# A change to a kernel

A Trainium2 kernel in raw Bass. Each change is traced through the code before it is run; then its result is given, and at the end why.

## The inputs

From the reference program:

~~~python
kernel_name = 'mk_conv_preact_d4_conv_nhwc128_46fb7a'
~~~

The reference program's inputs, by name, type and shape:

~~~text
x: float32 [16, 64, 64, 128]
L0_conv_w_qkv: float32 [128, 384]
L0_conv_w_out: float32 [128, 128]
L0_conv_b_out: float32 [128]
L0_conv_g_ln: float32 [128]
L0_conv_b_ln: float32 [128]
L1_conv_w1: float32 [128, 128, 16, 2]
L1_conv_w2: float32 [128, 128, 16, 2]
L1_conv_ff_w0: float32 [128, 512]
L1_conv_ff_b0: float32 [512]
L1_conv_ff_w1: float32 [512, 128]
L1_conv_ff_b1: float32 [128]
L1_conv_ln_g: float32 [128]
L1_conv_ln_b: float32 [128]
L2_conv_in_proj_w: float32 [512, 128]
L2_conv_conv_w: float32 [256, 1, 3, 3]
L2_conv_conv_b: float32 [256]
L2_conv_x_proj_w: float32 [4, 40, 256]
L2_conv_dt_proj_w: float32 [4, 256, 8]
L2_conv_dt_proj_b: float32 [4, 256]
L2_conv_A_logs: float32 [1024, 16]
L2_conv_Ds: float32 [1024]
L2_conv_norm_g: float32 [256]
L2_conv_norm_b: float32 [256]
L2_conv_out_proj_w: float32 [128, 256]
L3_conv_w1: float32 [4, 32, 32]
L3_conv_dw: float32 [3, 3, 1, 128]
L3_conv_in_proj_w: float32 [256, 128]
L3_conv_conv1d_w: float32 [128, 3]
L3_conv_conv1d_b: float32 [128]
L3_conv_x_proj_w: float32 [24, 128]
L3_conv_dt_proj_w: float32 [128, 8]
L3_conv_dt_proj_b: float32 [128]
L3_conv_A_log: float32 [128, 8]
L3_conv_D_param: float32 [128]
L3_conv_out_proj_w: float32 [128, 128]
L3_conv_gamma: float32 [128]
L3_conv_beta: float32 [128]
L3_conv_w2: float32 [4, 32, 32]
L3_conv_wout: float32 [4, 32, 32]
~~~

## The kernel

This version passes the check below. Parts that the changes do not touch are left out, as marked.

~~~python
import numpy as np
import concourse.bass as bass
from concourse import mybir
from contextlib import ExitStack
LAYERS = 4
P = 128
HW = 64
L = HW * HW
NT = 512
NCH = L // NT
ROWS = NT // HW
PW = HW + 2
MODES = 16
HEADS, DH = 4, 32
KDIR = 4
SN = 16
SN3 = 8
# ... lines 18 to 50 left out
def program(nc, x_in, consts, d, out):
    fp32, bf16 = mybir.dt.float32, mybir.dt.bfloat16
    ALU, ACT, AXX = mybir.AluOpType, mybir.ActivationFunctionType, mybir.AxisListType.X
    MUL, ADD, SUB, MAX = ALU.mult, ALU.add, ALU.subtract, ALU.max
    B = x_in.shape[0]
    ctx = ExitStack()
    with ctx:
# ... lines 58 to 63 left out
        def sample_sem(name):
            s = sem(name)
            persistent.append(s)
            return s
        X = sb("X", L)
        XN = sb("XN", PW * PW)
        BIG1 = sb("BIG1", 2 * L + 8)
        BIG2 = sb("BIG2", 2 * L)
        WORK = sb("WORK", 14848)
        CST = sb("CST", NCONST)
        WK = sb("WK", P); WQV = sb("WQV", 2 * P); WO0 = sb("WO0", P)
        FW0 = sb("FW0", 4 * P); FW1 = sb("FW1", 4 * P)
        WZ2 = sb("WZ2", 2 * P); TAP2 = sb("TAP2", 9 * 2 * P); WO2 = sb("WO2", 2 * P)
        XP2 = sb("XP2", KDIR * 2 * 104); DTW2 = sb("DTW2", KDIR * 2 * P)
        DTB2 = sb("DTB2", KDIR * 2); AN2 = sb("AN2", KDIR * 2 * SN)
        BD1 = sb("BD1", P); TAP3 = sb("TAP3", 9 * P); WU3 = sb("WU3", P); TAPU3 = sb("TAPU3", 3 * P)
        WZ3 = sb("WZ3", P); XP3 = sb("XP3", 104); DTW3 = sb("DTW3", P); DTB3 = sb("DTB3", 1)
        AN3 = sb("AN3", SN3); WO3 = sb("WO3", P); W23 = sb("W23", P); WOUT3 = sb("WOUT3", P)
        SEL = sb("SEL", 32 * P, bf16)
        VEC = sb("VEC", 64)
        SM = sb("SM", 64)
        GST = sb("GST", NCH * 6)
# ... lines 86 to 92 stand in the diff
        EYE = cst["eye"]
        PS = ctx.enter_context(nc.psum_tensor("PS", [P, 8, NT], fp32))
        def bank(i):
            return PS[:, i, :]
        XNF = XN[:, 0:L]
        XN3 = XN[:, :].rearrange("p (h w) -> p h w", w=PW)
        def xn_tap(j, t):
            r, c = ROWS * j + t // 3, t % 3
            return XN3[:, r:r + ROWS, c:c + HW]
        def xn_mid(j):
            return xn_tap(j, 4)
        def ch(j, w=NT):
            return slice(j * w, (j + 1) * w)
        KC = BIG1[:, 0:L]
        KT = BIG1[:, L:2 * L]
        VT = WORK[:, 0:L]
        QT = WORK[:, L:2 * L]
        QC = WORK[:, 2 * L:3 * L]
# ... lines 111 to 113 left out
        T0 = 3 * L
        SQ = [WORK[:, T0 + NT * i:T0 + NT * (i + 1)] for i in range(2)]
        RS = [WORK[:, T0 + NT * i:T0 + NT * (i + 1)] for i in (2, 3)]
        LV = WORK[:, T0 + 4 * NT:T0 + 5 * NT]
        SPEC = BIG2[:, :].rearrange("p (x y r o) -> p x y r o", x=2, y=MODES, r=2)
        HF = BIG1[:, 0:L]
        XT = [WORK[:, NT * i:NT * (i + 1)] for i in range(2)]
        S1 = [a.rearrange("p (y b m) -> p y b m", y=MODES, b=3)
              for a in (BIG1[:, L:L + 3 * 1024], WORK[:, 1024:4096])]
        FS = [WORK[:, L + 2048 * i:L + 2048 * (i + 1)] for i in range(2)]
        FT = [WORK[:, 2 * L + 2048 * i:2 * L + 2048 * (i + 1)] for i in range(2)]
        H1 = [WORK[:, 2048 * i:2048 * (i + 1)] for i in range(2)]
        TB = [sb(f"TB{i}", NT, bf16) for i in range(2)]
        class Scan:
            def __init__(s, tag, halves, states, dirs, at, u0, y0, xp, dtw, dtb, an, hst, d0):
                s.tag, s.halves, s.states, s.dirs = tag, halves, states, dirs
                (s.p_xp, s.p_c1, s.p_r1, s.p_c2, s.p_r2, s.p_c3, s.p_dt, s.p_sp, s.p_cb, s.p_du) = at
                w = halves * NT
                at_col = [0]
                def take(n):
                    at_col[0] += n
                    return WORK[:, at_col[0] - n:at_col[0]]
                s.A = [take(w) for _ in range(2)]
                s.Bq = [take(w) for _ in range(4)]
                s.DT = [take(w) for _ in range(2)]
# ... lines 139 to 145 stand in the diff
                s.split_cast = sample_sem(tag + "_split_cast")
# ... lines 147 to 153 stand in the diff
                s.c_bcast = sample_sem(tag + "_c_bcast")
                s.decay = sample_sem(tag + "_decay")
                s.drive = sample_sem(tag + "_drive")
                s.scanned = sample_sem(tag + "_scanned")
                s.carried = sample_sem(tag + "_carried")
                s.weighed = sample_sem(tag + "_weighed")
                s.summed = sample_sem(tag + "_summed")
                s.y_taken = sample_sem(tag + "_y_taken")
            def cols(s, big, start, k, pos):
                v = big[:, start:start + s.halves * L]
                if k % 2 == 0:
                    return v.rearrange("p (d l) -> p d l", l=L)[:, :, bass.ds(pos * NT, NT)]
                return v.rearrange("p (d h w) -> p d w h", h=HW, w=HW)[:, :, bass.ds(pos * ROWS, ROWS), :]
            def like(s, ap, k):
                if k % 2 == 0:
                    return ap.rearrange("p (d l) -> p d l", l=NT)
                return ap.rearrange("p (d w h) -> p d w h", w=ROWS, h=HW)
# ... lines 171 to 187 stand in the diff
                return
            e.wait_ge(s, v)
        Z2 = BIG1[:, :2 * L].rearrange("p (d l) -> p d l", l=L)
        Y2 = BIG2[:, :].rearrange("p (d l) -> p d l", l=L)
        Q2 = [WORK[:, 1024 * i:1024 * (i + 1)].rearrange("p (d l) -> p d l", l=NT) for i in range(2)]
        R2 = [WORK[:, 2048 + NT * i:2048 + NT * (i + 1)] for i in range(2)]
        LV2 = WORK[:, 3072:3584]
        X1 = BIG1[:, 0:L + 2]
        X2G = BIG1[:, 0:L]
        U3 = BIG1[:, L + 4:2 * L + 4]
        Y3 = BIG2[:, 0:L]
        Z3 = BIG2[:, L:2 * L]
        weights_in = sem("weights_in"); zeroed = sem("zeroed"); vec_setup = sem("vec_setup")
        act_setup = sem("act_setup"); pe_setup = sem("pe_setup"); vec_ready = sem("vec_ready")
        sample_done = sem("sample_done"); next_sample = sem("next_sample")
        x_loaded = sample_sem("x_loaded"); spec_loaded = sample_sem("spec_loaded"); x_stored = sample_sem("x_stored")
# ... lines 204 to 230 left out
        XP2v = XP2[:, :].rearrange("p (k d c) -> p k d c", k=KDIR, d=2)
        LOADS = [(CST[:, :], consts), (VEC[:, 0:len(names)], d["vecs"]), (WK[:, :], d["wk"]), (WQV[:, :], d["wqv"]),
# ... lines 233 to 235 left out
                 (DTW2[96:96 + RANK, :], d["dtw2"]), (DTB2[:, :], d["dtb2"]), (AN2[:, :], d["al2"]),
                 (TAP3[:, :], d["dw3"].partition_broadcast(P)), (WU3[:, :], d["inpu3"]), (WZ3[:, :], d["inpz3"]),
                 (TAPU3[:, :], d["cw3"].partition_broadcast(P)), (DTW3[96:96 + RANK, :], d["dtw3"]),
                 (DTB3[:, :], d["dtb3"]), (AN3[:, :], d["al3"]), (WO3[:, :], d["wo3"]), (XP3[:, 96:104], d["xdt3"])]
# ... lines 240 to 243 left out
        BLOCKS += [(XP3[:, 32 * r:32 * r + 2 * SN3], d["xbc3"]) for r in range(3)]
        NLOADS = 16 * (len(LOADS) + len(BLOCKS))
        @block.sync
        def _(e):
# ... lines 248 to 253 left out
            with e.Fori(0, B) as b:
                e.dma_start(X[:, :], x_in[bass.ds(b, 1), :, :].rearrange("o p l -> (o p) l")).then_inc(x_loaded, 16)
                e.dma_start(BIG2[:, 0:L], d["spec1"]).then_inc(spec_loaded, 16)
                e.dma_start(BIG2[:, L:2 * L], d["spec2"]).then_inc(spec_loaded, 16)
                e.wait_ge(x_added, NCH * LAYERS)
                e.dma_start(out[bass.ds(b, 1), :, :].rearrange("o p l -> (o p) l"), X[:, :]).then_inc(x_stored, 16)
                e.wait_ge(x_stored, 16)
                e.wait_ge(sample_done, 4)
                for s in persistent + [sample_done]:
                    e.sem_clear(s)
                e.sem_inc(next_sample, 1)
        def meet(e, b):
            e.sem_inc(sample_done, 1)
            e.wait_ge(next_sample, b + 1)
        @block.gpsimd
        def _(e):
            for t in (BD1, W23, WOUT3):
                nc.gpsimd.memset(t[:, :], 0.0).then_inc(zeroed, 1)
# ... lines 272 to 284 stand in the diff
                        after(e, S.b_copied, N, k, c, n + 1)
                        after(e, S.summed, N, k, c, n - 3)
                        q = S.Bq[n % 4].rearrange("p (d l) -> p d l", l=NT)
# ... lines 288 to 295 stand in the diff
                if LAYERS > 2:
                    e.wait_ge(gn_stats, 3)
                    nc.gpsimd.memset(XN3[:, 0, :], 0.0).then_inc(frame_zero, 1)
                    nc.gpsimd.memset(XN3[:, PW - 1, :], 0.0).then_inc(frame_zero, 1)
                    edge = XN[:, PW - 1:PW - 1 + (PW - 1) * PW].rearrange("p (h w) -> p h w", w=PW)[:, :, 0:2]
                    e.wait_ge(frame_zero, 2)
                    nc.gpsimd.memset(edge, 0.0).then_inc(frame_zero, 1)
                    scan(S2)
                    for j in range(NCH):
                        e.wait_ge(y_norm, j + 1)
                        e.wait_ge(z_act, 2 * NCH)
                        nc.gpsimd.tensor_tensor(Y2[:, :, ch(j)], Y2[:, :, ch(j)], Z2[:, :, ch(j)], MUL).then_inc(y_gated, 1)
                if LAYERS > 3:
                    e.wait_ge(y_gated, NCH)
                    e.wait_ge(y_out, NCH)
                    nc.gpsimd.memset(X1[:, 0:2], 0.0).then_inc(pad3, 1)
                    scan(S3)
                    for j in range(NCH):
                        e.wait_ge(S3.y_taken, j + 1)
                        e.wait_ge(z3_act, NCH)
                        nc.gpsimd.tensor_tensor(Y3[:, ch(j)], Y3[:, ch(j)], Z3[:, ch(j)], MUL).then_inc(g3_gated, 1)
# ... lines 317 to 319 left out
        def _(e):
            def mm(o, w, r, start=True, stop=True):
                return nc.tensor.matmul(o, w, r, start=start, stop=stop)
            def group_norm(layer):
                e.wait_ge(gn_stats, layer + 1)
                mm(bank(7)[:, 0:1], cst["grp"], SM[:, 0:1]).then_inc(gn_mean, 1)
                e.wait_ge(gn_var, layer + 1)
                mm(bank(7)[:, 1:2], cst["grp"], SM[:, 4:5]).then_inc(gn_gvar, 1)
# ... lines 328 to 342 left out
            def block0():
# ... lines 344 to 356 left out
                def context(g):
                    e.wait_ge(kT_copied, g + 1)
                    for t in range(4 * g, 4 * g + 4):
                        r = mm(bank(6)[:, 0:P], VT[:, ch(t, P)], KT[:, ch(t, P)], t == 0, t == L // P - 1)
# ... lines 361 to 382 left out
            def block1():
                e.wait_ge(spec_loaded, 32)
                for x in range(2):
# ... lines 386 to 397 left out
                    for g in range(NCH):
# ... lines 399 to 401 left out
                        for i in range(4):
                            t = 4 * g + i
                            tile = XNF[:, ch(t, P)] if x == 0 else XNF[:, t:L:HW // 2]
# ... lines 405 to 442 left out
                    for f in range(4):
                        if j:
                            e.wait_ge((h_reluA, h_reluV)[f // 2], 2 * (j - 1) + f % 2 + 1)
                        mm(bank(4 + f), FW0[:, ch(f, P)], HF[:, ch(j)]).then_inc(h_proj, 1)
                def project(j):
                    if j == 0:
                        hidden(0)
                    if j + 1 < NCH:
                        hidden(j + 1)
                    e.wait_ge(h_reluA, 2 * j + 2)
                    e.wait_ge(h_reluV, 2 * j + 2)
                    for f in range(4):
                        r = mm(bank(j % 2), FW1[:, ch(f, P)], H1[j % 2][:, ch(f)], f == 0, f == 3)
                    return r
                tail(1, project)
            def scan(S):
# ... lines 459 to 465 stand in the diff
                        wt = S.XP[:, 104 * (w * k + h):104 * (w * k + h + 1)]
                        r = mm(S.like(bank(6), k)[0:104, 0] if k % 2 else bank(6)[0:104, :], wt, src[:, h], h == 0, h == w - 1)
                    r.then_inc(S.rows_ready, 1)
# ... lines 469 to 475 stand in the diff
                        .then_inc(S.dt_raw, 1)
                def bcast_b(k, c, par, n):
                    after(e, S.split_cast, 4, k, c, 4)
                    after(e, S.b_copied, N, k, c, n - 1)
                    mm(bank(4 + n % 2), SEL[0:96, ch(n, P)], TB[par][0:96, :]).then_inc(S.b_bcast, 1)
                def bcast_c(k, c, par, n):
# ... lines 482 to 490 stand in the diff
                                f(*nxt, 1 - par, n + ahead - N)
                        after(e, S.weighed, N, k, c, n + 1)
                        if n == 0:
                            after(e, S.y_taken, 1, k, c, 0)
                        for h in range(w):
                            r = mm(bank(h), EYE, S.Bq[n % 4][:, ch(h)], n == 0, n == N - 1)
                        r.then_inc(S.summed, 1)
                        if nxt and n == S.p_xp:
                            rows(*nxt, 1 - par)
                        if nxt and n == S.p_dt:
                            for h in range(w):
                                steps(*nxt, h)
                rows(0, 0, 0)
                for h in range(w):
# ... lines 505 to 512 stand in the diff
                for j in range(NCH):
                    for h in range(2):
                        c = 2 * j + h
                        if c >= 4:
                            e.wait_ge(conv_act, c - 3)
                        for t in range(9):
                            r = mm(bank(c % 4), TAP2[:, 256 * t + P * h:256 * t + P * (h + 1)], xn_tap(j, t), t == 0, t == 8)
                        r.then_inc(conv_done, 1)
                e.wait_ge(conv_act, 2 * NCH)
                scan(S2)
                e.wait_ge(S2.y_taken, KDIR * NCH)
                for j in range(NCH):
                    for h in range(2):
                        c = 2 * j + h
                        if c >= 2:
# ... lines 528 to 554 left out
            def block3():
# ... lines 556 to 562 left out
                for j in range(NCH):
# ... lines 564 to 566 left out
                    for t in range(3):
                        r = mm(bank(2 + j % 2), TAPU3[:, ch(t, P)], X1[:, NT * j + t:NT * j + t + NT], t == 0, t == 2)
                    r.then_inc(u3_proj, 1)
                for j in range(NCH):
                    if j >= 2:
                        e.wait_ge(z3_act, j - 1)
                    mm(bank(4 + j % 2), WZ3[:, :], X1[:, NT * j + 2:NT * j + 2 + NT]).then_inc(z3_proj, 1)
# ... lines 574 to 578 left out
                scan(S3)
# ... lines 580 to 582 left out
                e.wait_ge(S3.y_taken, NCH)
# ... lines 584 to 591 left out
            mm(bank(7)[:, 0:1], cst["cen"], vec["b_out"])
            mm(bank(7)[:, 1:2], cst["cen"], vec["ffb1"]).then_inc(pe_setup, 1)
            e.wait_ge(vec_ready, 1)
            with e.Fori(0, B) as b:
# ... lines 596 to 600 left out
        def _(e):
            chain = [0]
            chain_sem = [act_setup]
            def act(o, i, f, **k):
                return nc.scalar.activation(o, i, f, **k)
# ... lines 606 to 609 left out
            def group_norm(layer):
                e.wait_ge(gn_gvar, layer + 1)
                link(act(SM[:, 6:7], bank(7)[:, 1:2], ACT.Ln, bias=vec["eps"]))
                act(SM[:, 7:8], SM[:, 6:7], ACT.Exp, scale=-0.5).then_inc(gn_rstd, 1)
            def tail(layer, bias):
                base = NCH * layer
                def rstd(j):
# ... lines 617 to 619 left out
                    link(act(LV, bank(2 + j % 2), ACT.Ln, bias=vec["eps"]))
                    if j >= 2:
                        e.wait_ge(x_added, base + j - 1)
                    act(RS[j % 2], LV, ACT.Exp, scale=-0.5).then_inc(t_rstd, 1)
                for j in range(NCH):
# ... lines 625 to 627 left out
                    act(SQ[j % 2], bank(j % 2), ACT.Square, bias=bias).then_inc(t_sq, 1)
# ... lines 629 to 631 left out
            def block0():
# ... lines 633 to 640 left out
                act(KC, KC, ACT.Exp, bias=KMX[:, 9:10], accum_out=KMX[:, 10:11]).then_inc(k_exp, 1)
# ... lines 642 to 647 left out
                tail(0, vec["b_out_c"])
            def block1():
                def spectra(x, q):
# ... lines 651 to 658 left out
                    act(o, ps, ACT.Copy, scale=-1.0).then_inc(f_specn, 1)
# ... lines 660 to 672 left out
                def relu(j):
                    for f in range(2):
# ... lines 675 to 677 left out
                        act(H1[j % 2][:, ch(f)], bank(4 + f), ACT.Relu, bias=vec[f"ffb0_{f}"]).then_inc(h_reluA, 1)
                base = NCH
                def square(j):
# ... lines 681 to 683 left out
                    act(SQ[j % 2], bank(j % 2), ACT.Square, bias=vec["ffb1_c"]).then_inc(t_sq, 1)
                def rstd(j):
# ... lines 686 to 688 left out
                    link(act(LV, bank(2 + j % 2), ACT.Ln, bias=vec["eps"]))
                    if j >= 2:
                        e.wait_ge(x_added, base + j - 1)
                    act(RS[j % 2], LV, ACT.Exp, scale=-0.5).then_inc(t_rstd, 1)
                relu(0)
                for j in range(NCH):
                    if j + 1 < NCH:
                        relu(j + 1)
                    square(j)
                    if j:
                        rstd(j - 1)
                rstd(NCH - 1)
            def scan(S):
                w, N = S.halves, S.states
                def split(k, c, par, part):
                    if part == 0:
                        after(e, S.rows_ready, 1, k, c, 1)
                        after(e, S.b_bcast, N, k, c, -N)
                        after(e, S.c_bcast, N, k, c, -N)
                        act(TB[par][0:96, :], bank(6)[0:96, :], ACT.Copy).then_inc(S.split_cast, 1)
                        act(S.R[96:96 + RANK, :], bank(6)[96:96 + RANK, :], ACT.Copy).then_inc(S.split_cast, 1)
                    else:
# ... lines 711 to 731 stand in the diff
                        elif nxt:
                            copy_b(*nxt, 0)
                        if nxt and n == S.p_c1:
                            split(*nxt, 1 - par, 0)
                        if nxt and n == S.p_c2:
                            split(*nxt, 1 - par, 1)
# ... lines 738 to 744 stand in the diff
                            r = act(S.A[n % 2][:, ch(h)], S.DT[par][:, ch(h)], ACT.Exp, scale=S.AN[:, col:col + 1])
# ... lines 746 to 752 stand in the diff
                split(0, 0, 0, 2)
                for h in range(w):
                    softplus(0, 0, h)
                copy_b(0, 0, 0)
                S.chunks(e, body)
            def exp_and_log():
                e.preload_act_table_set("natural_log_exp_and_others")
            def block2():
                for j in range(NCH):
                    for h in range(2):
                        c = 2 * j + h
                        e.wait_ge(conv_done, c + 1)
                        act(BIG1[:, h * L + j * NT:h * L + (j + 1) * NT], bank(c % 4), ACT.Silu,
                            bias=vec[f"cb{h}"]).then_inc(conv_act, 1)
                exp_and_log()
                e.wait_ge(conv_act, 2 * NCH)
                scan(S2)
                e.wait_ge(S2.du_ready, KDIR * NCH)
# ... lines 771 to 780 left out
                def rstd(j):
# ... lines 782 to 784 left out
                    link(act(LV2, bank(2 + j % 2), ACT.Ln, bias=vec["eps"], scale=0.5))
                    if j >= 2:
                        e.wait_ge(y_norm, j - 1)
                    act(R2[j % 2], LV2, ACT.Exp, scale=-0.5).then_inc(y_rstd, 1)
# ... lines 789 to 793 left out
            def block3():
                for j in range(NCH):
                    e.wait_ge(c3_done, j + 1)
                    act(X1[:, 2 + j * NT:2 + (j + 1) * NT], bank(j % 2), ACT.Silu).then_inc(c3_act, 1)
                for j in range(NCH):
                    e.wait_ge(u3_proj, j + 1)
                    act(U3[:, ch(j)], bank(2 + j % 2), ACT.Silu, bias=vec["cb3"]).then_inc(u3_act, 1)
# ... lines 801 to 807 left out
                scan(S3)
                base = 2 * NCH
                def rstd(j):
# ... lines 811 to 813 left out
                    link(act(LV, bank(2 + j % 2), ACT.Ln, bias=vec["eps"]))
                    if j >= 2:
                        e.wait_ge(g3_fused, j - 1)
                    act(RS[j % 2], LV, ACT.Exp, scale=-0.5).then_inc(t_rstd, 1)
# ... lines 818 to 827 left out
            for t in (AN2, AN3):
                link(act(t[:, :], t[:, :], ACT.Exp))
                link(act(t[:, :], t[:, :], ACT.Copy, scale=-1.0))
            with e.Fori(0, B) as b:
# ... lines 832 to 838 left out
        def _(e):
# ... lines 840 to 846 left out
            def group_norm(layer):
# ... lines 848 to 854 left out
                V.bn_aggr(SM[:, 0:2], GST[:, :]).then_inc(gn_stats, 1)
                e.wait_ge(gn_mean, layer + 1)
                link(V.tensor_copy(SM[:, 5:6], bank(7)[:, 0:1]))
                link(V.tensor_sub(SM[:, 2:3], SM[:, 0:1], SM[:, 5:6]))
                link(V.tensor_tensor(SM[:, 3:4], SM[:, 2:3], SM[:, 2:3], MUL))
                V.tensor_tensor(SM[:, 4:5], SM[:, 3:4], SM[:, 1:2], ADD).then_inc(gn_var, 1)
                e.wait_ge(gn_rstd, layer + 1)
                link(V.tensor_tensor(SM[:, 8:9], SM[:, 5:6], SM[:, 7:8], MUL))
                for h in range(2):
                    o, i = XNF[:, ch(h, L // 2)], X[:, ch(h, L // 2)]
# ... lines 865 to 867 left out
                    V.tensor_scalar(o, i, SM[:, 7:8], SM[:, 8:9], MUL, SUB).then_inc(xn_ready, 1)
            def tail(layer, bias, g, b):
                for j in range(NCH):
                    e.wait_ge(t_rstd, NCH * layer + j + 1)
                    t = RS[j % 2]
                    V.scalar_tensor_tensor(t, bank(j % 2), bias, t, ADD, MUL).then_inc(t_norm, 1)
                    e.wait_ge(t_norm, NCH * layer + j + 1)
                    link(V.tensor_scalar(t, t, g, b, MUL, ADD))
                    V.tensor_tensor(X[:, ch(j)], X[:, ch(j)], t, ADD).then_inc(x_added, 1)
            def block0():
# ... lines 878 to 882 left out
                V.tensor_scalar(KMX[:, 9:10], KMX[:, 8:9], -1.0, None, MUL).then_inc(k_shift, 1)
                for g in range(2 * NCH):
# ... lines 885 to 888 left out
                    V.tensor_tensor(QT[:, ch(g, 256)].rearrange("p (t h d) -> p t h d", t=2, d=DH), q,
                                    m.unsqueeze(3).to_broadcast([P, 2, HEADS, DH]), SUB).then_inc(q_shifted, 1)
                for i in range(4):
# ... lines 892 to 896 left out
                    V.tensor_tensor(q, q, s.unsqueeze(2).to_broadcast([P, 32, DH]), MUL).then_inc(q_norm, 1)
# ... lines 898 to 901 left out
                V.tensor_tensor(CT, bank(6)[:, 0:P], cst["head"], MUL).then_inc(ctx_masked, 1)
# ... lines 903 to 905 left out
                V.tensor_scalar(M2S, bank(6)[:, P:2 * P], KMX[:, 11:12], float(DH) ** -0.5, MUL, MUL).then_inc(m2_ready, 1)
                tail(0, vec["b_out_c"], vec["g0"], vec["b0"])
            def block1():
# ... lines 909 to 931 left out
                for x in range(2):
                    for j in range(NCH):
# ... lines 934 to 936 left out
                        else:
# ... lines 938 to 940 left out
                            V.tensor_tensor(h, h, w3(bank(2 + j % 2), a=ROWS), ADD).then_inc(f_sum, 1)
                def relu(j):
                    for f in range(2, 4):
                        e.wait_ge(h_proj, 4 * j + f + 1)
                        if j >= 2:
                            e.wait_ge(t_proj, NCH + j - 1)
                        V.tensor_scalar(H1[j % 2][:, ch(f)], bank(4 + f), vec[f"ffb0_{f}"], 0.0, ADD, MAX).then_inc(h_reluV, 1)
                relu(0)
                for j in range(NCH):
                    if j + 1 < NCH:
                        relu(j + 1)
                    e.wait_ge(t_rstd, NCH + j + 1)
                    t = RS[j % 2]
                    V.scalar_tensor_tensor(t, bank(j % 2), vec["ffb1_c"], t, ADD, MUL).then_inc(t_norm, 1)
                    e.wait_ge(t_norm, NCH + j + 1)
                    link(V.tensor_scalar(t, t, vec["g1"], vec["b1"], MUL, ADD))
                    V.tensor_tensor(X[:, ch(j)], X[:, ch(j)], t, ADD).then_inc(x_added, 1)
            def scan(S):
                w, N = S.halves, S.states
                def rest(k, c, par, part):
                    after(e, S.split_cast, 4, k, c, 3 if part else 1)
# ... lines 962 to 980 stand in the diff
                    y = S.cols(BIG2, S.y0, k, pos)
                    if k == 0:
                        u = S.cols(BIG1, S.u0, k, pos)
                        for h in range(w):
                            dd = vec[f"Dt{h}" if w == 2 else "Dp3"]
                            r = V.scalar_tensor_tensor(y[:, h], u[:, h], dd, bank(h), MUL, ADD)
                        r.then_inc(S.y_taken, 1)
                    else:
                        if k == 1:
                            after(e, S.y_taken, 1, k, 0, 0)
                        ps = PS[:, 0:w, :]
# ... lines 992 to 1011 stand in the diff
                        if isinstance(c, int) and c == NCH - 1:
# ... lines 1013 to 1040 stand in the diff
                def centre(j):
                    e.wait_ge(y_mean, j + 1)
                    y = Y2[:, :, ch(j)]
                    for h in range(2):
                        r = V.scalar_tensor_tensor(Y2[:, h, ch(j)], bank(j % 2), -0.5, Y2[:, h, ch(j)], MUL, ADD)
                    r.then_inc(y_cent, 1)
                def add(j):
                    e.wait_ge(y_out, j + 1)
                    V.tensor_tensor(X[:, ch(j)], X[:, ch(j)], bank(6 + j % 2), ADD).then_inc(x_added, 1)
                centre(0)
                for j in range(NCH):
                    if j + 1 < NCH:
                        centre(j + 1)
                    e.wait_ge(y_rstd, j + 1)
                    e.wait_ge(y_sq, j + 1)
                    y = Y2[:, :, ch(j)]
                    link(V.tensor_tensor(y, y, R2[j % 2].unsqueeze(1).to_broadcast([P, 2, NT]), MUL))
                    for h in range(2):
                        r = V.tensor_scalar(Y2[:, h, ch(j)], Y2[:, h, ch(j)], vec[f"ng{h}"], vec[f"nb{h}"], MUL, ADD)
# ... lines 1060 to 1063 left out
            def block3():
                scan(S3)
                for j in range(NCH):
                    e.wait_ge(t_rstd, 2 * NCH + j + 1)
                    t = RS[j % 2]
                    V.tensor_tensor(t, bank(j % 2), t, MUL).then_inc(t_norm, 1)
                    e.wait_ge(t_norm, 2 * NCH + j + 1)
                    link(V.tensor_scalar(t, t, vec["gam3"], vec["bet3"], MUL, ADD))
                    e.wait_ge(z3_act, 2 * NCH)
                    V.tensor_tensor(Y3[:, ch(j)], t, X2G[:, ch(j)], MUL).then_inc(g3_fused, 1)
                for j in range(NCH):
                    e.wait_ge(g3_out, j + 1)
                    V.tensor_tensor(X[:, ch(j)], X[:, ch(j)], bank(4 + j % 2), ADD).then_inc(x_added, 1)
            e.wait_ge(weights_in, NLOADS)
            def centre_rows(t):
                link(V.reduce_sum(SM[:, 10:11], t, AXX))
                link(V.tensor_scalar(SM[:, 11:12], SM[:, 10:11], -1.0 / P, None, MUL))
                link(V.tensor_scalar(t, t, SM[:, 11:12], None, ADD))
# ... lines 1082 to 1084 left out
            for h in range(2):
                link(V.tensor_tensor(vec[f"Dt{h}"], vec[f"D{h}"], vec[f"D{h + 2}"], ADD))
                link(V.tensor_tensor(vec[f"Dt{h}"], vec[f"Dt{h}"], vec[f"D{h + 4}"], ADD))
                link(V.tensor_tensor(vec[f"Dt{h}"], vec[f"Dt{h}"], vec[f"D{h + 6}"], ADD))
            for t, wt, n in ((TAP2, BIG1[:, 0:256], 9), (TAP3, BD1[:, :], 9), (TAPU3, WU3[:, :], 3)):
                wide = wt.unsqueeze(1).to_broadcast([P, n, wt.shape[1]])
                link(V.tensor_tensor(w3(t[:, :], a=n), w3(t[:, :], a=n), wide, MUL))
            e.wait_ge(pe_setup, 1)
            link(V.tensor_copy(vec["b_out_c"], bank(7)[:, 0:1]))
            V.tensor_copy(vec["ffb1_c"], bank(7)[:, 1:2]).then_inc(vec_ready, 1)
            e.wait_ge(vec_ready, 1)
            with e.Fori(0, B) as b:
                chain[0], chain_sem[0] = 0, dve_chain
                for layer, run in enumerate((block0, block1, block2, block3)[:LAYERS]):
                    group_norm(layer)
                    run()
                e.wait_ge(x_added, NCH * LAYERS)
                meet(e, b)
def kernel(**inputs):
    import concourse.bacc as _bacc
    from concourse.bass_utils import run_bass_kernel_spmd as _run
    a = {n: np.asarray(v) for n, v in inputs.items()}
    x = a["x"]
    B = x.shape[0]
    col = lambda v: v.reshape(P, 1)
    q, k, v = np.split(a["L0_conv_w_qkv"], 3, axis=1)
    Ds = a["L2_conv_Ds"].reshape(KDIR * 2, P)
    fill = lambda c: np.full((P, 1), c, np.float32)
    cols = [a["L0_conv_b_out"], fill(0), a["L0_conv_g_ln"], a["L0_conv_b_ln"], a["L1_conv_ff_b1"], fill(0),
# ... lines 1114 to 1120 stand in the diff
    halves = lambda w: w.reshape(*w.shape[:-1], 2, P)
    weights = {
        "vecs": np.concatenate([col(c) for c in cols], 1),
        "wk": k, "wqv": np.concatenate([q, v], 1), "wo0": a["L0_conv_w_out"],
        "spec1": a["L1_conv_w1"].transpose(0, 2, 3, 1).reshape(P, -1),
        "spec2": a["L1_conv_w2"].transpose(0, 2, 3, 1).reshape(P, -1),
        "ffw0": a["L1_conv_ff_w0"], "ffw1": a["L1_conv_ff_w1"].reshape(4, P, P).transpose(1, 0, 2),
        "inpx": ip2[:, :2 * P], "inpz": ip2[:, 2 * P:],
        "cw2": a["L2_conv_conv_w"].reshape(2 * P, 9).T.reshape(-1),
        "wo2": a["L2_conv_out_proj_w"].T.reshape(2, P, P).transpose(1, 0, 2).reshape(P, -1),
        "dtw2": a["L2_conv_dt_proj_w"].transpose(2, 0, 1).reshape(RANK, -1),
        "dtb2": a["L2_conv_dt_proj_b"].reshape(KDIR * 2, P).T,
        "al2": a["L2_conv_A_logs"].reshape(KDIR * 2, P, SN).transpose(1, 0, 2).reshape(P, -1),
        "xdt2": xp[..., :RANK], "xbc2": xp[..., RANK:],
        "dw3": a["L3_conv_dw"].reshape(-1), "inpu3": ip3[:, :P], "inpz3": ip3[:, P:],
        "cw3": a["L3_conv_conv1d_w"].T.reshape(-1), "dtw3": a["L3_conv_dt_proj_w"].T,
# ... lines 1137 to 1143 left out
    sources = {"x": x.reshape(B, L, P).transpose(0, 2, 1), "consts": shape_constants(), **weights}
# ... lines 1145 to 1148 left out
    out = nc.dram_tensor("out_0_dram", (B, P, L), mybir.dt.float32, kind="ExternalOutput").ap()
# ... lines 1150 to 1152 left out
~~~

## The check

Each version is built for the chip and then run in the instruction-level simulator with its race detector on. The run must end, and the outputs must be finite and agree with the reference within bounds. A version can fail by a data race, a semaphore race, a deadlock, NaN or inf, wrong values, a read of memory that it has not written, or a refusal by the build. The simulator fills memory that was never written with NaN and refuses most reads of bytes that still belong to an earlier tile. The race detector takes semaphore waits and drains, with what follows from them, as order. Queue order serves between TensorE's matmuls and transposes, except in the row-tile case below; on another engine it does not order a compute instruction's write after an earlier compute instruction's read, whatever the distance. It also counts as data races, when nothing orders them, two engines on one PSUM bank and 32-partition quadrant, reads included; two matmuls from different row tiles of one tiling mode into one bank and quadrant; and two Pool instructions in which different Q7 cores both read or both write the same 16 partitions, the cores being counted from each operand's start partition. A wait on an engine's compute instruction covers its earlier compute instructions. Most reads of SBUF or PSUM bytes last written under another tensor's name are refused, padding included.

## Change 1, to the kernel above

~~~diff
--- before.py
+++ after.py
@@ -86,7 +86,7 @@
         HST2 = sb("HST2", 2 * SN); HST3 = sb("HST3", SN3)
         names = ["b_out", "b_out_c", "g0", "b0", "ffb1", "ffb1_c", "g1", "b1", "ffb0_0", "ffb0_1", "ffb0_2",
                  "ffb0_3", "cb0", "cb1", "ng0", "ng1", "nb0", "nb1", "D0", "D1", "D2", "D3", "D4", "D5", "D6",
-                 "D7", "Dt0", "Dt1", "cb3", "Dp3", "gam3", "bet3", "eps", "one", "eps1", "zero"]
+                 "D7", "Dt0", "Dt1", "cb3", "Dp3", "gam3", "bet3", "eps", "one", "mhalf", "edge"]
         vec = {n: VEC[:, i:i + 1] for i, n in enumerate(names)}
         vcol = {n: i for i, n in enumerate(names)}
         cst = {n: CST[:, a:b] for n, (a, b) in CONST_COLS.items()}
@@ -139,7 +139,7 @@
                 s.DU = [take(w) for _ in range(2)]
                 s.Bs = [take(NT) for _ in range(2)]
                 s.R = take(NT)
-                s.TA, s.E, s.LE, s.RL = (take(NT) for _ in range(4))
+                s.TA, s.E, s.LE, s.RL, s.MK = (take(NT) for _ in range(5))
                 s.u0, s.y0 = u0, y0
                 s.XP, s.DTW, s.DTB, s.AN, s.HST, s.D = xp, dtw, dtb, an, hst, d0
                 s.rows_ready = sample_sem(tag + "_rows_ready")
@@ -147,7 +147,8 @@
                 s.split_rest = sample_sem(tag + "_split_rest")
                 s.dt_raw = sample_sem(tag + "_dt_raw")
                 s.softplus = sample_sem(tag + "_softplus")
-                s.dt_steps = sample_sem(tag + "_dt_steps")
+                s.log_steps = sample_sem(tag + "_log_steps")
+                s.dt_sum = sample_sem(tag + "_dt_sum")
                 s.du_ready = sample_sem(tag + "_du_ready")
                 s.b_bcast = sample_sem(tag + "_b_bcast")
                 s.b_copied = sample_sem(tag + "_b_copied")
@@ -171,17 +172,16 @@
             def position(s, k, c):
                 return c if k < 2 else c * -1 + (NCH - 1)
             def chunks(s, e, body):
-                def pair(k, c, after):
-                    body(k, c, 0, (k, c + 1))
-                    body(k, c + 1, 1, after)
+                def pair(k, c, before, after):
+                    body(k, c, 0, before, (k, c + 1))
+                    body(k, c + 1, 1, (k, c), after)
                 for k in range(s.dirs):
-                    if k == 0:
-                        pair(0, 0, (0, 2))
-                    with e.Fori(1 if k == 0 else 0, NCH // 2 - 1) as i:
-                        pair(k, 2 * i, (k, 2 * i + 2))
-                    pair(k, NCH - 2, (k + 1, 0) if k + 1 < s.dirs else None)
-        S2 = Scan("s2", 2, SN, KDIR, (2, 3, 4, 5, 6, 7, 8, 9, 10, 13), 0, 0, XP2, DTW2, DTB2, AN2, HST2, None)
-        S3 = Scan("s3", 1, SN3, 1, (0, 1, 1, 2, 2, 3, 3, 4, 4, 5), L + 4, 0, XP3, DTW3, DTB3, AN3, HST3, None)
+                    pair(k, 0, (k - 1, NCH - 1) if k else None, (k, 2))
+                    with e.Fori(1, NCH // 2 - 1) as i:
+                        pair(k, 2 * i, (k, 2 * i - 1), (k, 2 * i + 2))
+                    pair(k, NCH - 2, (k, NCH - 3), (k + 1, 0) if k + 1 < s.dirs else None)
+        S2 = Scan("s2", 2, SN, KDIR, (1, 3, 4, 6, 7, 9, 5, 7, 8, 14), 0, 0, XP2, DTW2, DTB2, AN2, HST2, None)
+        S3 = Scan("s3", 1, SN3, 1, (0, 2, 2, 4, 4, 6, 2, 4, 5, 7), L + 4, 0, XP3, DTW3, DTB3, AN3, HST3, None)
         def after(e, s, per_chunk, k, c, off):
             v = c * per_chunk + (k * NCH * per_chunk + off)
             if isinstance(v, int) and v <= 0:
@@ -272,13 +272,17 @@
             nc.gpsimd.memset(XP3[:, 0:96], 0.0).then_inc(zeroed, 1)
             def scan(S):
                 w, N = S.halves, S.states
+                def make_dt(k, c, par, h):
+                    after(e, S.log_steps, 3 * w, k, c, 3 * h + 3)
+                    after(e, S.decay, N, k, c, -N)
+                    nc.gpsimd.tensor_tensor(S.DT[par][:, ch(h)], S.LE, S.RL, ADD).then_inc(S.dt_sum, 1)
                 def make_du(k, c, par):
-                    after(e, S.dt_steps, 4 * w, k, c, 4 * w)
+                    after(e, S.dt_sum, w, k, c, w)
                     after(e, S.drive, N, k, c, -N)
                     pos = S.position(k, c)
                     nc.gpsimd.tensor_tensor(S.like(S.DU[par], k), S.like(S.DT[par], k), S.cols(BIG1, S.u0, k, pos),
                                             MUL).then_inc(S.du_ready, 1)
-                def body(k, c, par, nxt):
+                def body(k, c, par, prv, nxt):
                     for n in range(N):
                         if n == 0:
                             after(e, S.du_ready, 1, k, c, 1)
@@ -288,8 +292,14 @@
                         u = S.DU[par].rearrange("p (d l) -> p d l", l=NT)
                         nc.gpsimd.tensor_tensor(q, u, S.Bs[n % 2].unsqueeze(1).to_broadcast([P, w, NT]),
                                                 MUL).then_inc(S.drive, 1)
+                        if nxt and n == S.p_cb + 1:
+                            make_dt(*nxt, 1 - par, 0)
+                        if nxt and w == 2 and n == S.p_cb + 5:
+                            make_dt(*nxt, 1 - par, 1)
                         if nxt and n == S.p_du:
                             make_du(*nxt, 1 - par)
+                for h in range(w):
+                    make_dt(0, 0, 0, h)
                 make_du(0, 0, 0)
                 S.chunks(e, body)
             with e.Fori(0, B) as b:
@@ -459,7 +469,7 @@
                 w, N = S.halves, S.states
                 def rows(k, c, par):
                     after(e, S.split_rest, 2, k, c, 0)
-                    after(e, S.softplus, 4 * w, k, c, 0)
+                    after(e, S.softplus, 6 * w, k, c, 0)
                     pos = S.position(k, c)
                     src = S.cols(BIG1, S.u0, k, pos)
                     for h in range(w):
@@ -469,7 +479,7 @@
                 def steps(k, c, h):
                     after(e, S.split_cast, 4, k, c, 2)
                     if h == 0:
-                        after(e, S.softplus, 4 * w, k, c, 0)
+                        after(e, S.softplus, 6 * w, k, c, 0)
                     else:
                         after(e, S.split_rest, 2, k, c, 1)
                     mm(bank(7 - h), S.DTW[96:96 + RANK, P * (w * k + h):P * (w * k + h + 1)], S.R[96:96 + RANK, :])\
@@ -482,9 +492,9 @@
                     after(e, S.split_cast, 4, k, c, 4)
                     after(e, S.weighed, N, k, c, n - 1)
                     mm(bank(2 + n % 2), SEL[0:96, ch(N + n, P)], TB[par][0:96, :]).then_inc(S.c_bcast, 1)
-                def body(k, c, par, nxt):
+                def body(k, c, par, prv, nxt):
                     for n in range(N):
-                        for f, ahead in ((bcast_b, 3), (bcast_c, 1)):
+                        for f, ahead in ((bcast_b, 4), (bcast_c, 2)):
                             if n + ahead < N:
                                 f(k, c, par, n + ahead)
                             elif nxt:
@@ -505,8 +515,10 @@
                     steps(0, 0, h)
                 bcast_b(0, 0, 0, 0)
                 bcast_b(0, 0, 0, 1)
+                bcast_c(0, 0, 0, 0)
+                bcast_c(0, 0, 0, 1)
                 bcast_b(0, 0, 0, 2)
-                bcast_c(0, 0, 0, 0)
+                bcast_b(0, 0, 0, 3)
                 S.chunks(e, body)
             def block2():
                 e.wait_ge(frame_zero, 3)
@@ -711,21 +723,23 @@
                         after(e, S.split_rest, 2, k, c, part)
                         act(TB[par][0:96, :], S.R[0:96, :], ACT.Copy).then_inc(S.split_cast, 1)
                 def softplus(k, c, h):
-                    own = lambda i: after(e, S.softplus, 4 * w, k, c, 4 * h + i)
+                    own = lambda i: after(e, S.softplus, 6 * w, k, c, 6 * h + i)
                     bias = S.DTB[:, w * k + h:w * k + h + 1]
                     after(e, S.dt_raw, w, k, c, h + 1)
-                    after(e, S.dt_steps, 4 * w, k, c, 4 * h)
+                    after(e, S.dt_sum, w, k, c, h)
                     act(S.TA, bank(7 - h), ACT.Abs, bias=bias).then_inc(S.softplus, 1)
                     own(1)
                     act(S.E, S.TA, ACT.Exp, scale=-1.0).then_inc(S.softplus, 1)
                     own(2)
+                    act(S.TA, S.E, ACT.Identity, bias=vec["mhalf"], scale=1.0 / 3).then_inc(S.softplus, 1)
+                    act(S.MK, S.E, ACT.Relu, bias=vec["edge"], scale=-1.0).then_inc(S.softplus, 1)
                     act(S.LE, S.E, ACT.Ln, bias=vec["one"]).then_inc(S.softplus, 1)
                     act(S.RL, bank(7 - h), ACT.Relu, bias=bias).then_inc(S.softplus, 1)
                 def copy_b(k, c, n):
                     after(e, S.b_bcast, N, k, c, n + 1)
                     after(e, S.drive, N, k, c, n - 1)
                     act(S.Bs[n % 2], bank(4 + n % 2), ACT.Copy).then_inc(S.b_copied, 1)
-                def body(k, c, par, nxt):
+                def body(k, c, par, prv, nxt):
                     for n in range(N):
                         if n + 1 < N:
                             copy_b(k, c, n + 1)
@@ -738,7 +752,7 @@
                         if nxt and n == S.p_c3:
                             split(*nxt, 1 - par, 2)
                         if n == 0:
-                            after(e, S.dt_steps, 4 * w, k, c, 4 * w)
+                            after(e, S.dt_sum, w, k, c, w)
                         after(e, S.scanned, N, k, c, n - 1)
                         for h in range(w):
                             col = (w * k + h) * N + n
@@ -746,7 +760,7 @@
                         r.then_inc(S.decay, 1)
                         if nxt and n == S.p_sp:
                             softplus(*nxt, 0)
-                        if nxt and w == 2 and n == S.p_sp + 2:
+                        if nxt and w == 2 and n == S.p_sp + 4:
                             softplus(*nxt, 1)
                 split(0, 0, 0, 0)
                 split(0, 0, 0, 1)
@@ -962,19 +976,15 @@
                     src = bank(6)[0:96, :] if part == 0 else S.R[0:96, :]
                     V.scalar_tensor_tensor(S.R[0:96, :], TB[par][0:96, :], cst["m1" if part == 0 else "m2"][0:96, :],
                                            src, MUL, ADD).then_inc(S.split_rest, 1)
-                def make_dt(k, c, par, h):
-                    own = lambda i: after(e, S.dt_steps, 4 * w, k, c, 4 * h + i)
-                    after(e, S.softplus, 4 * w, k, c, 4 * h + 4)
-                    after(e, S.decay, N, k, c, -N)
-                    V.tensor_scalar(S.TA, S.E, 1.0, -1.0, ADD, ADD).then_inc(S.dt_steps, 1)
+                def log_small(k, c, h):
+                    own = lambda i: after(e, S.log_steps, 3 * w, k, c, 3 * h + i)
+                    after(e, S.softplus, 6 * w, k, c, 6 * h + 6)
+                    V.tensor_tensor(S.TA, S.TA, S.E, MUL).then_inc(S.log_steps, 1)
                     own(1)
-                    V.tensor_tensor(S.TA, S.E, S.TA, SUB).then_inc(S.dt_steps, 1)
+                    V.scalar_tensor_tensor(S.TA, S.TA, 1.0, S.E, ADD, MUL).then_inc(S.log_steps, 1)
                     own(2)
-                    V.tensor_tensor(S.TA, S.TA, S.LE, ADD).then_inc(S.dt_steps, 1)
-                    own(3)
-                    if h == 0:
-                        after(e, S.du_ready, 1, k, c, -1)
-                    V.tensor_tensor(S.DT[par][:, ch(h)], S.TA, S.RL, ADD).then_inc(S.dt_steps, 1)
+                    V.memset(SM[:, 12:13], 0.0)
+                    V.copy_predicated(S.LE, S.MK.bitcast(mybir.dt.uint32), S.TA).then_inc(S.log_steps, 1)
                 def take_y(k, c):
                     after(e, S.summed, N, k, c, N)
                     pos = S.position(k, c)
@@ -992,20 +1002,22 @@
                         if k % 2:
                             ps = ps.rearrange("p d (w h) -> p d w h", h=HW)
                         V.tensor_tensor(y, y, ps, ADD).then_inc(S.y_taken, 1)
-                def body(k, c, par, nxt):
+                def states(k, c, n):
+                    after(e, S.decay, N, k, c, n + 1)
+                    after(e, S.drive, N, k, c, n + 1)
+                    after(e, S.carried, N, k, c, n + 1 - N)
+                    q = S.Bq[n % 4]
+                    for h in range(w):
+                        a, b = S.A[n % 2][:, ch(h)], q[:, ch(h)]
+                        if k >= 2:
+                            a, b = a[:, ::-1], b[:, ::-1]
+                        first = k == 0 and isinstance(c, int) and c == 0
+                        r = V.tensor_tensor_scan(b, a, b, 0.0 if first else S.HST[:, w * n + h:w * n + h + 1], MUL, ADD)
+                    r.then_inc(S.scanned, 1)
+                def body(k, c, par, prv, nxt):
                     rev = k >= 2
                     for n in range(N):
-                        after(e, S.decay, N, k, c, n + 1)
-                        after(e, S.drive, N, k, c, n + 1)
-                        after(e, S.carried, N, k, c, n + 1 - N)
                         q = S.Bq[n % 4]
-                        for h in range(w):
-                            a, b = S.A[n % 2][:, ch(h)], q[:, ch(h)]
-                            if rev:
-                                a, b = a[:, ::-1], b[:, ::-1]
-                            first = k == 0 and isinstance(c, int) and c == 0
-                            r = V.tensor_tensor_scan(b, a, b, 0.0 if first else S.HST[:, w * n + h:w * n + h + 1], MUL, ADD)
-                        r.then_inc(S.scanned, 1)
                         after(e, S.scanned, N, k, c, n + 1)
                         last = 0 if rev else NT - 1
                         ends = q.rearrange("p (d l) -> p d l", l=NT)[:, :, last]
@@ -1013,28 +1025,32 @@
                             V.memset(S.HST[:, w * n:w * n + w], 0.0).then_inc(S.carried, 1)
                         else:
                             V.tensor_copy(S.HST[:, w * n:w * n + w], ends).then_inc(S.carried, 1)
+                        if n + 1 < N:
+                            states(k, c, n + 1)
+                        elif nxt:
+                            states(*nxt, 0)
                         after(e, S.c_bcast, N, k, c, n + 1)
                         after(e, S.carried, N, k, c, n + 1)
                         qv = q.rearrange("p (d l) -> p d l", l=NT)
                         V.tensor_tensor(qv, qv, bank(2 + n % 2).unsqueeze(1).to_broadcast([P, w, NT]), MUL)\
                             .then_inc(S.weighed, 1)
-                        if n == 0 and par == 1:
-                            take_y(k, c - 1)
+                        if n == 0 and prv:
+                            take_y(*prv)
                         if nxt and n == S.p_r1:
                             rest(*nxt, 1 - par, 0)
                         if nxt and n == S.p_r2:
                             rest(*nxt, 1 - par, 1)
                         if nxt and n == S.p_cb:
-                            make_dt(*nxt, 1 - par, 0)
-                        if nxt and w == 2 and n == S.p_cb + 2:
-                            make_dt(*nxt, 1 - par, 1)
-                    if par == 1:
-                        take_y(k, c)
+                            log_small(*nxt, 0)
+                        if nxt and w == 2 and n == S.p_cb + 4:
+                            log_small(*nxt, 1)
                 rest(0, 0, 0, 0)
                 rest(0, 0, 0, 1)
                 for h in range(w):
-                    make_dt(0, 0, 0, h)
+                    log_small(0, 0, h)
+                states(0, 0, 0)
                 S.chunks(e, body)
+                take_y(S.dirs - 1, NCH - 1)
             def block2():
                 scan(S2)
                 e.wait_ge(S2.y_taken, KDIR * NCH)
@@ -1114,7 +1130,7 @@
             a["L1_conv_ln_g"], a["L1_conv_ln_b"], *a["L1_conv_ff_b0"].reshape(4, P),
             *a["L2_conv_conv_b"].reshape(2, P), *a["L2_conv_norm_g"].reshape(2, P), *a["L2_conv_norm_b"].reshape(2, P),
             *Ds, fill(0), fill(0), a["L3_conv_conv1d_b"], a["L3_conv_D_param"], a["L3_conv_gamma"], a["L3_conv_beta"],
-            fill(1e-5), fill(1), fill(0), fill(0)]
+            fill(1e-5), fill(1), fill(-0.5), fill(1 / 128)]
     xp = a["L2_conv_x_proj_w"].reshape(KDIR, RANK + 2 * SN, 2, P).transpose(3, 0, 2, 1)
     xp3 = a["L3_conv_x_proj_w"].T
     ip2, ip3 = a["L2_conv_in_proj_w"].T, a["L3_conv_in_proj_w"].T
~~~

### Trace

1. Hunks in order.
 - Vec names: "eps1" and "zero" become "mhalf" and "edge".
 - Scan buffers: new `s.MK`, NT columns of WORK.
 - Semaphores: dt_steps becomes log_steps and dt_sum.
 - `chunks`: passes `before`, peels c=0 for every k; both position tuples change.
 - Pool: gains make_dt.
 - PE: softplus count 4w to 6w, bcast_b ahead 4, bcast_c ahead 2, longer prologue.
 - ACT: softplus becomes six instructions; h=1 moves to p_sp+4.
 - DVE: make_dt becomes log_small; scans move to `states`, run one state ahead; take_y runs one chunk late.
 - Host: two fill values.

2. Space. For S2, w=1024: A 2048, Bq to 6144, DT to 8192, DU to 10240, Bs to 11264, R to 11776, five buffers to 14336. WORK has 14848. MK is 13824:14336, the columns of RS[1]. Block1's DVE reads of RS[1] precede its x_added and the gn_stats of layer 2, which ACT follows through gn_gvar. S3 ends at 9216. Both fit under the one tensor name.

3. Names and fills. The list ends "eps", "one", "mhalf", "edge" and the host fills 1e-5, 1, -0.5, 1/128, in order. No printed line uses "eps1" or "zero"; left-out lines cannot be judged.

4. Arithmetic. E=exp(-|x|). Identity gives TA=E/3-1/2; DVE gives TA·E, then (TA+1)·E = E-E²/2+E³/3. MK=relu(1/128-E) is nonzero bits exactly where E<1/128, and `copy_predicated(S.LE, S.MK.bitcast(uint32), S.TA)` replaces LE there. The dropped term is E³/4 relative, about 1e-7. Above the edge, rounding 1+E costs under 1e-5 relative. Pool adds relu(x). The values are right. The Trainium skill's activation page lists relu and abs in every table set, identity among the fillers.

5. Counts. Softplus: Abs, Exp, Identity, Relu, Ln, Relu = 6, matching `6 * h + 6` and 6w. log_steps: three increments, the memset has none, matching 3w. dt_sum: one per h, matching w.

6. Are TA, E, MK, LE, RL reused too early? The Identity writes TA after `own(2)`, so Exp's read is over. DVE starts after softplus 6h+6, past ACT's reads of E. The next Abs waits `after(e, S.dt_sum, w, k, c, h)`; that Pool add waited log_steps 3h+3, after copy_predicated. So all five buffers are free.

7. Inside log_small: own(1) stands between the two TA writers and own(2) before copy_predicated reads TA. The memset of SM[:, 12:13] has no wait, but consecutive memsets have own(1) of the next call between them. Column 12 has no printed reader; KMX's definition is left out, yet its use is in block0, which recomputes it each sample.

8. DT on Pool. make_dt writes DT[par] for chunk c after decay ≥ N(c-1), so ACT's reads of c-2 are done. Pool's own read in make_du(c-2) was waited by `after(e, S.du_ready, 1, k, c, 1)` at n=0 of body c-2. make_du waits dt_sum w(c+1) before reading, and the skill's warning on core order does not bite since partitions match. Operands are SBUF only, legal for Pool.

9. Prologue, S2: can it stall? PE rows, steps; ACT split 0,1,2 with DVE rest 0,1; softplus(0); DVE log_small(0); Pool make_dt(0) makes dt_sum 1; softplus(1); log_small(1); make_dt(1); make_du. PE bcast_b(2) needs b_copied 1, given after softplus. bcast_b(3) needs b_copied 2, from copy_b(1) at ACT body n=0, needing only bcast_b(1). `states(0,0,0)` needs ACT decay 1 and Pool drive 1. It runs.

10. Steady state, S3, N=8, the tight one. At n=4 PE issues bcast_b(next,0), which waits split_cast 4 of next, from ACT n=6. That split waits split_rest 2, DVE n=4, after states(5) and weighed(4). decay(5) is ACT n=5, needing scanned 4. drive(5) needs summed 2. weighed(4) needs c_bcast(4), issued by PE at n=2. copy_b(7) at ACT n=6 needs bcast_b(7), PE n=3. Nothing needs PE n=4, so no cycle.

11. End of chunk, S3. DVE n=7 runs states(next,0) before weighed(7). It needs decay(next,0): ACT passes copy_b(next,1), needing bcast_b(next,1) from PE n=5; dt_sum, from Pool n=6 after log_small at DVE n=5; and scanned 7. drive(next,0) needs b_copied from ACT n=7 and summed(4), PE n=4. PE n=7's bcast_b(next,3) needs copy_b(next,1), and its bcast_c(next,1) needs weighed(7). All earlier than the waiter; it ends.

12. Middle, S2. softplus(1) at ACT n=11 waits Pool n=9, which waits DVE n=8, needing decay(9) and softplus(0) at ACT n=7. log_small(1) at DVE n=12 follows states(13); decay(13) comes after ACT n=11. make_dt(1) at Pool n=13 follows drive(13), already given. dt_raw for n=7 comes from PE n=5 after splits at ACT 3 and DVE 4. No loop.

13. The moved scans. states(n+1) reads HST after `carried` N(c-1)+n+2, the copy of the same state one chunk earlier. The HST write for n waits scanned n+1. A[n%2] is rewritten after scanned n-1. Bq[n%4] is rewritten after summed n-3, which follows weighed and carried. At a direction's end c is an int 7 and HST is zeroed.

14. PSUM. bcast_b(n) waits b_copied n-1, so bank 4+n%2's previous copy is done; bcast_c(n) waits weighed n-1, likewise for banks 2,3. Bank 6 goes rows, split and rest, steps(1), softplus(1), with rows(next) after softplus 6w. Split's second read is quadrant 3 while rest reads quadrants 0 to 2. For S3, banks 2 and 3 were read by ACT's u3 Silu before its splits. No collision.

15. Delayed take_y. take_y(c-1) at n=0 of body c waits summed N·c; PE's first EYE matmul of c waits y_taken for c-1, and states(1), weighed(0) before it do not need that matmul. Across k, prv=(k-1,7), and the final call covers (dirs-1,7). At k=1 the wait is y_taken 8, met in body (1,0). ACT overwriting BIG1 after du_ready 32 follows take_y of k=0 through log_steps. In S3, U3 is read by the last take_y, and the printed block3 lines after the scan do not write U3.

16. Forecast. No trace led to a fault. The riskiest new access is Pool's write of DT from LE and RL while ACT reuses those scratch buffers; `after(e, S.dt_sum, w, k, c, h)` closes it. The residue is in left-out lines and in the builder's view of copy_predicated's mask. A pass is expected.

Verdict before the run: it passes the check (chance of passing: 83 in 100).

### Result

The version passed the check.

## Why change 1 passed

A near version deadlocked:

~~~text
DeadlockException: Deadlock detected!
simulate(): machine quiescent with 19 timeline(s) still parked — deadlock:
  Core 0: ACT waits for PE, PE waits for DVE, DVE waits for ACT.
  The program has branches, so an instruction said to be still to come may never run.
  Core 0: ACT is stuck at I-9065 (Activation, kernel.py:617): s2_rows_ready (Sem100) is 1 and must be >= 2. PE I-3444 (Matmult, kernel.py:332) adds 1 on each pass of its loop, and PE is stuck in that loop at I-3487; 23 more instructions would add to it.
[cut]
~~~

From that version to this one:

~~~diff
--- before.py
+++ after.py
@@ -181,6 +181,6 @@
                         pair(k, 2 * i, (k, 2 * i - 1), (k, 2 * i + 2))
                     pair(k, NCH - 2, (k, NCH - 3), (k + 1, 0) if k + 1 < s.dirs else None)
-        S2 = Scan("s2", 2, SN, KDIR, (2, 3, 4, 5, 6, 7, 8, 9, 10, 13), 0, 0, XP2, DTW2, DTB2, AN2, HST2, None)
-        S3 = Scan("s3", 1, SN3, 1, (0, 1, 1, 2, 2, 3, 3, 4, 4, 5), L + 4, 0, XP3, DTW3, DTB3, AN3, HST3, None)
+        S2 = Scan("s2", 2, SN, KDIR, (1, 3, 4, 6, 7, 9, 5, 7, 8, 14), 0, 0, XP2, DTW2, DTB2, AN2, HST2, None)
+        S3 = Scan("s3", 1, SN3, 1, (0, 2, 2, 4, 4, 6, 2, 4, 5, 7), L + 4, 0, XP3, DTW3, DTB3, AN3, HST3, None)
         def after(e, s, per_chunk, k, c, off):
             v = c * per_chunk + (k * NCH * per_chunk + off)
@@ -295,5 +295,5 @@
                         if nxt and n == S.p_cb + 1:
                             make_dt(*nxt, 1 - par, 0)
-                        if nxt and w == 2 and n == S.p_cb + 3:
+                        if nxt and w == 2 and n == S.p_cb + 5:
                             make_dt(*nxt, 1 - par, 1)
                         if nxt and n == S.p_du:
@@ -761,5 +761,5 @@
                         if nxt and n == S.p_sp:
                             softplus(*nxt, 0)
-                        if nxt and w == 2 and n == S.p_sp + 2:
+                        if nxt and w == 2 and n == S.p_sp + 4:
                             softplus(*nxt, 1)
                 split(0, 0, 0, 0)
@@ -1043,5 +1043,5 @@
                         if nxt and n == S.p_cb:
                             log_small(*nxt, 0)
-                        if nxt and w == 2 and n == S.p_cb + 2:
+                        if nxt and w == 2 and n == S.p_cb + 4:
                             log_small(*nxt, 1)
                 rest(0, 0, 0, 0)
~~~

The easiest break is the distance between PE's `rows(*nxt, ...)` and ACT's `split(*nxt, 1 - par, 0)`. DVE now runs `states(k, c, n + 1)` before it weighs state n. PE at n issues rows only after `after(e, S.weighed, N, k, c, n + 1)`, so rows at p_xp needs decay(p_xp+1). ACT issues split before the decay of the same n, so p_c1 must be at least p_xp+2. That rule comes from the code.

The near version had p_xp 2, p_c1 3 for S2. ACT at n=3 waits for rows_ready 2 before decay(3). Rows at PE n=2 needs weighed 3, and DVE reaches it only after the scan of state 3, which needs decay(3). This matches ACT on PE, PE on DVE, DVE on ACT, with s2_rows_ready 1 of 2. PE's wait is likely the weighed 3 in bcast_c(4).

Now rows sit at 1, split at 3: decay(2) is issued at ACT n=2, before the split. S3 has 0 and 2. The rest-to-split pairs got the same room: 4 and 6, 7 and 9 in S2; 2 and 4, 4 and 6 in S3. In the kernel before change 1, the old tuple was safe because the scan of state n was issued in turn n, so weighed(2) needed only decay(2).

The trace in hindsight. The forecast was right. Step 10 came nearest to the deciding point: it followed a rest-to-split wait in S3 through states(5) and decay(5), at ACT n=5 ahead of the split at n=6. Steps 11 and 12 closed the chunk end and the softplus chain. None ran the p_xp to p_c1 pair, rows against the first split, which is where the near version stopped; step 16 named the scratch buffers as the riskiest access instead. Steps 3 and 7 rested partly on left-out lines, and step 16 left copy_predicated's mask open. The pass settles these for the build and simulator; a chip run is not run.

To carry over. When one engine's loop is moved a state ahead, recount every cross-engine wait issued at a fixed loop position: a consumer placed before that engine's own next product may now need one more turn of distance.
